# A change to a kernel

A Trainium2 kernel in Tile for eight cores. Each change is traced through the code before it is run; then its result is given, and at the end why.

## The inputs

From the reference program:

~~~python
kernel_name = 'mk_adj_resnorm_d2_adj_r2_4374d4'
_drawn_inputs = setup_float32
def setup_float32(seed: int=0):
    np.random.seed(seed)
    _w = jnp.asarray
    def _rec_inputs():
        import jax
        import jax.numpy as jnp
        _gk = jax.random.key(0)
        x = 7.22e-05 + 1 * jax.random.normal(jax.random.fold_in(_gk, 1), (1354, 512), jnp.float32)
        _a = jax.random.bernoulli(jax.random.fold_in(_gk, 2), 0.0118168, (1354, 1354))
        _a = jnp.logical_or(_a, jnp.eye(1354, dtype=bool))
        _af = _a.astype(jnp.float32)
        _af = _af * jax.random.uniform(jax.random.fold_in(_gk, 3), (1354, 1354), jnp.float32, 0.05, 1)
        adj = _af
        return (x, adj)
    x, adj = _rec_inputs()
    def _L0_gnn_setup():
        import jax, jax.numpy as jnp
        import numpy as np
        N = 4096
        IN_FEATURES = 512
        OUT_FEATURES = 512
        key = jax.random.key(0)
        k_x, k_adj, k_w, k_b = jax.random.split(key, 4)
        x = jax.random.normal(k_x, (N, IN_FEATURES), dtype=jnp.float32)
        adj = jax.random.uniform(k_adj, (N, N), dtype=jnp.float32)
        stdv = 1.0 / np.sqrt(OUT_FEATURES)
        weight = jax.random.uniform(k_w, (IN_FEATURES, OUT_FEATURES), dtype=jnp.float32, minval=-stdv, maxval=stdv)
        bias = jax.random.uniform(k_b, (OUT_FEATURES,), dtype=jnp.float32, minval=-stdv, maxval=stdv)
        return {'x': x, 'adj': adj, 'weight': weight, 'bias': bias}
    _L0_gnn_all = _L0_gnn_setup()
    _L0_gnn_in = {k: v for k, v in _L0_gnn_all.items() if k in ('weight', 'bias')}
    del _L0_gnn_all
    def _L1_gnn_setup():
        import jax, jax.numpy as jnp
        import numpy as np
        N = 4096
        D = 512
        def adjacent_mat(adj):
            adj = adj + jnp.eye(adj.shape[0], dtype=adj.dtype)
            deg = jnp.sum(adj, axis=1)
            dinv = jnp.where(deg > 0, deg ** (-0.5), 0.0).astype(adj.dtype)
            return dinv[:, None] * adj * dinv[None, :]
        key = jax.random.key(0)
        k1, k2 = jax.random.split(key)
        x = jax.random.normal(k1, (N, D), dtype=jnp.float32)
        Coefficient2 = 1e-08 * jnp.ones((N, N), dtype=jnp.float32)
        A = jax.random.uniform(k2, (N, N), dtype=jnp.float32)
        return {'x': x, 'Coefficient2': Coefficient2, 'A': A}
    _L1_gnn_all = _L1_gnn_setup()
    _L1_gnn_in = {k: v for k, v in _L1_gnn_all.items() if k in ()}
    del _L1_gnn_all
    return {'x': x, 'adj': adj, 'L0_gnn_weight': _L0_gnn_in['weight'], 'L0_gnn_bias': _L0_gnn_in['bias']}
def setup_float32(seed=0):
    import zlib
    import numpy as np
    out = dict(_drawn_inputs(seed))
    spreads = {}
    factors = {}
    for name, (base, spread) in spreads.items():
        noise = np.random.default_rng([zlib.crc32(name.encode()), seed]).standard_normal(out[name].shape)
        drawn = base * np.exp(spread * noise) if base else spread * noise
        out[name] = jnp.asarray(drawn.astype(out[name].dtype))
    for name, factor in factors.items():
        out[name] = (out[name] * factor).astype(out[name].dtype)
    return out
def setup_inputs():
    return {k: jnp.asarray(v).astype(jnp.bfloat16) for k, v in setup_float32(0).items()}
~~~

## The kernel

This version passes the check below.

~~~python
import numpy as np
from concourse import mybir
import concourse.bass as bass
from concourse.masks import make_identity
ACT = mybir.ActivationFunctionType
ALU = mybir.AluOpType
AX = mybir.AxisListType
N = 1354
D = 512
H = 256
L = 171
ST = 169
MT = [(0, 128), (128, 43)]
KN = [128] * 10 + [88]
CH = [slice(0, H), slice(H, D)]
def input_shard_spec():
    return {}
def kernel(tc, ins, outs):
    nc = tc.nc
    bf = mybir.dt.bfloat16
    f32 = mybir.dt.float32
    A, x, W, b = ins["adj"], ins["x"], ins["L0_gnn_weight"], ins["L0_gnn_bias"]
    out = outs[0]
    G = [list(range(8))]
    mask_np = np.ones((88, 1), np.float32)
    for R in range(7):
        mask_np[R * 11 + 9] = 0
        mask_np[R * 11 + 10] = 0
    mask_d = nc.inline_tensor(mask_np)
    tmask_np = np.ones((8, 43), np.float32)
    tmask_np[:7, 41:] = 0
    tmask_d = nc.inline_tensor(tmask_np)
    def dram(h, off, dims):
        return bass.AP(tensor=h[:, :].tensor, offset=off, ap=[list(d) for d in dims])
    def sub(t, off, dims):
        a = t[:]
        return bass.AP(tensor=a.tensor, offset=a.offset + off, ap=[list(a.ap[0])] + [list(d) for d in dims])
    with (
        tc.sbuf_pool(name="sb", bufs=1) as sb,
        tc.psum_pool(name="ps", bufs=1) as ps,
    ):
        def pt_bank(shape, dt):
            return ps.tile(shape, dt, name="pt", bufs=3)
        def pu_bank():
            return ps.tile([128, 512], f32, name="pu", bufs=5)
        def pair(nm, dt, w=D):
            return [sb.tile([m, w], dt, name=f"{nm}{i}") for i, (_, m) in enumerate(MT)]
        arow = pair("arow", bf, N)
        xrow = pair("xrow", bf)
        xm = [sb.tile([128, 2, D], bf, name=f"xm{j}") for j in range(4)]
        xt = sb.tile([128, 2, D], bf, name="xt")
        xz = sb.tile([88, D], bf, name="xz")
        acol = sb.tile([128, 10, L], bf, name="acol")
        acolz = sb.tile([88, L], bf, name="acolz")
        ws = [sb.tile([128, 2, D], bf, name=f"ws{j}") for j in range(2)]
        bs = sb.tile([1, D], bf, name="bs")
        mask = sb.tile([88, 1], f32, name="mask")
        tmk = sb.tile([43, 1], f32, name="tmk")
        tmb = sb.tile([43, 1], bf, name="tmb")
        ones = sb.tile([128, 128], bf, name="ones")
        epst = sb.tile([128, 1], f32, name="epst")
        warm = sb.tile([128, 1], f32, name="warm")
        ident = sb.tile([128, 128], bf, name="ident")
        arp = [sb.tile([m, 3, 128], bf, name=f"arp{i}") for i, (_, m) in enumerate(MT)]
        art = sb.tile([128, 10, L], bf, name="art")
        artz = sb.tile([88, L], bf, name="artz")
        asum = sb.tile([128, 10, L], bf, name="asum")
        asumz = sb.tile([88, L], bf, name="asumz")
        ut = sb.tile([128, 4, L], bf, name="ut")
        rsum = sb.tile([128, 2], f32, name="rsum")
        cpart = sb.tile([128, 32], f32, name="cpart")
        junk = sb.tile([43, N], bf, name="junk")
        cpm = sb.tile([128, 8, 2], f32, name="cpm")
        cpt = sb.tile([43, 8, 2], f32, name="cpt")
        dd = sb.tile([128, 2], f32, name="dd")
        dg = sb.tile([128, 2], f32, name="dg")
        dinv = sb.tile([128, 2], f32, name="dinv")
        dhalf = sb.tile([128, 2], f32, name="dhalf")
        x1 = pair("x1", f32)
        zd = pair("zd", f32)
        zr = pair("zr", bf)
        tr = pair("tr", bf)
        orow = pair("or", bf)
        zm = [sb.tile([128, 8, H], bf, name=f"zm{h}") for h in range(2)]
        zt = [sb.tile([128, 2, H], bf, name=f"zt{h}") for h in range(2)]
        zz = [sb.tile([88, H], bf, name=f"zz{h}") for h in range(2)]
        tm = [sb.tile([128, 8, H], bf, name=f"tm{h}") for h in range(2)]
        tt = [sb.tile([128, 2, H], bf, name=f"tt{h}") for h in range(2)]
        tz = [sb.tile([88, H], bf, name=f"tz{h}") for h in range(2)]
        o0 = sb.tile([128, 8, D], bf, name="o0")
        o1 = sb.tile([43, 8, D], bf, name="o1")
        Z = (zm, zt, zz)
        T = (tm, tt, tz)
        shared = [t[:] for t in zm + zt + zz + tm + tt + tz + [o0, o1, cpm, cpt]]
        with (
            tc.collective(replica_groups=G, shared_outs=shared, sems=7) as cc,
            tc.manual_schedule(),
        ):
            xv = x[:1352, :].rearrange("(r l) f -> l r f", r=8)
            nc.sync.dma_start(out=xm[0][:], in_=xv[0:128, 0:2, :])
            pid = nc.sync.partition_id()
            for i, (o, m) in enumerate(MT):
                nc.sync.dma_start(out=arow[i][:], in_=A[bass.ds(pid * ST + o, m), :])
            nc.sync.dma_start(out=tmk[:], in_=tmask_d[bass.ds(pid, 1), :].rearrange("a l -> l a"))
            for j in range(1, 4):
                nc.sync.dma_start(out=xm[j][:], in_=xv[0:128, 2 * j:2 * j + 2, :])
            for k in range(2):
                nc.sync.dma_start(out=xt[:, k, :], in_=dram(x, (128 + 16 * k) * D, [[ST * D, 8], [D, 16], [1, D]]))
            nc.sync.dma_start(out=xz[:], in_=dram(x, 160 * D, [[ST * D, 8], [D, 11], [1, D]]))
            for i, (o, m) in enumerate(MT):
                nc.sync.dma_start(out=xrow[i][:], in_=x[bass.ds(pid * ST + o, m), :])
            for j in range(2):
                nc.sync.dma_start(out=ws[j][:], in_=W[256 * j:256 * j + 256, :].rearrange("(k p) f -> p k f", p=128))
            nc.scalar.dma_start(out=bs[:], in_=b[:].unsqueeze(0))
            nc.scalar.dma_start(out=mask[:], in_=mask_d[:, :])
            nc.vector.memset(ones[:], 1.0)
            nc.vector.memset(epst[:], 1e-5)
            nc.vector.memset(rsum[:], 0.0)
            nc.vector.memset(dd[:], 0.0)
            nc.scalar.activation(warm[:], epst[:], ACT.Sqrt)
            make_identity(nc, ident[:])
            def spin(n, w=None):
                r = ones[:] if w is None else w
                pw = pt_bank([128, 512], f32)
                for _ in range(n):
                    nc.tensor.matmul(pw[:, :r.shape[-1]], lhsT=ones[:], rhs=r, start=True, stop=True)
            spin(40)
            def arT_in(i, q):
                return arow[i][:, ST * q:ST * q + 128] if q < 8 else arp[i][:, q - 8, :KN[q]]
            def perm(i):
                nc.vector.tensor_copy(arp[i][:, 0:2, :].rearrange("p q (r s) -> p q r s", r=8), sub(arow[i], 128, [[16, 2], [ST, 8], [1, 16]]))
                nc.vector.tensor_copy(arp[i][:, 2, 0:88].rearrange("p (r s) -> p r s", r=8), sub(arow[i], 160, [[ST, 8], [1, 11]]))
            perm(0)
            nc.vector.tensor_copy(tmb[:], tmk[:])
            perm(1)
            for gs in ((0, 1, 2), (3, 4, 5)):
                pts = [pt_bank([128, 2, 256], f32) for _ in gs]
                for i, (o, m) in enumerate(MT):
                    for g, pt in zip(gs, pts):
                        for k, q in enumerate((2 * g, 2 * g + 1)):
                            if q < 11:
                                nc.tensor.matmul(pt[:KN[q], k, o:o + m], lhsT=arT_in(i, q), rhs=ident[:m, :m], start=True, stop=True)
                for g, pt in zip(gs, pts):
                    if g == 5:
                        nc.vector.tensor_scalar(artz[:], pt[:88, 0, :L], mask[:], None, op0=ALU.mult)
                    elif g % 2 == 0:
                        nc.scalar.copy(art[:, 2 * g:2 * g + 2, :], pt[:, :, :L])
                    else:
                        nc.vector.tensor_copy(art[:, 2 * g:2 * g + 2, :], pt[:, :, :L])
            pc = pu_bank()
            for i, (o, m) in enumerate(MT):
                for i2, (o2, m2) in enumerate(MT):
                    for S in range(8):
                        cc_ = 16 * i2 + 2 * S + i
                        nc.tensor.matmul(pc[:m2, cc_:cc_ + 1], lhsT=arow[i][:, ST * S + o2:ST * S + o2 + m2],
                                         rhs=(ones[:, 0:1] if i == 0 else tmb[:]), start=True, stop=True)
            nc.scalar.copy(cpart[:, 0:16], pc[:, 0:16])
            nc.scalar.copy(cpart[:43, 16:32], pc[:43, 16:32])
            nc.vector.tensor_reduce(rsum[:, 0:1], arow[0][:], axis=AX.X, op=ALU.add)
            nc.scalar.activation(junk[:], arow[1][:], ACT.Copy, accum_out=rsum[:43, 1:2])
            cc.remote_dma_broadcast_einops(cpm[:], cpart[:, 0:16].rearrange("p (r f) -> p r f", f=2), remote_sem=cc.sems[6], rearrange="R p S f -> S p R f")
            cc.remote_dma_broadcast_einops(cpt[:], cpart[:43, 16:32].rearrange("p (r f) -> p r f", f=2), remote_sem=cc.sems[6], rearrange="R p S f -> S p R f")
            nc.gpsimd.memset(acol[0:1, 0, 0:1], 0.0)
            nc.gpsimd.memset(acol[0:1, 8, 0:1], 0.0)
            av = A[:1352, :].rearrange("(r l) f -> l r f", r=8)
            nc.sync.dma_start(out=acol[:, 0:8, :], in_=av[0:128, :, bass.ds(pid * ST, L)])
            for k in range(2):
                nc.sync.dma_start(out=acol[:, 8 + k, :], in_=A[:1352, :].rearrange("(r l) f -> r l f", r=8)[:, 128 + 16 * k:144 + 16 * k, bass.ds(pid * ST, L)])
            nc.sync.dma_start(out=acolz[:], in_=bass.AP(tensor=A[:, :].tensor, offset=A[160:161, bass.ds(pid * ST, L)].offset, ap=[[ST * N, 8], [N, 11], [1, L]]))
            def AT(q):
                return art[:, q, :] if q < 10 else artz[:]
            def AS(q):
                return asum[:, q, :] if q < 10 else asumz[:]
            def xk(q, ft):
                c = slice(ft * 128, ft * 128 + 128)
                if q < 8:
                    return xm[q // 2][:, q % 2, c]
                return xt[:, q - 8, c] if q < 10 else xz[:, c]
            pu = [pu_bank() for _ in range(4)]
            for q in range(8):
                for ft in range(4):
                    nc.tensor.matmul(pu[ft][:, :L], lhsT=xk(q, ft), rhs=AT(q), start=(q == 0), stop=False)
            for ft in range(4):
                for q in range(8, 11):
                    nc.tensor.matmul(pu[ft][:, :L], lhsT=xk(q, ft), rhs=AT(q), start=False, stop=(q == 10))
                if ft % 2:
                    nc.scalar.copy(ut[:, ft, :], pu[ft][:, :L])
                else:
                    nc.vector.tensor_copy(ut[:, ft, :], pu[ft][:, :L])
            cc.wait_inc(cc.sems[6], 32, acquire=[cpm[:], cpt[:]])
            nc.vector.tensor_reduce(dd[:, 0:1], cpm[:], axis=AX.XY, op=ALU.add)
            nc.vector.tensor_reduce(dd[:43, 1:2], cpt[:], axis=AX.XY, op=ALU.add)
            nc.vector.tensor_tensor(dd[:], dd[:], rsum[:], op=ALU.add)
            nc.vector.tensor_scalar(dd[:], dd[:], 0.5, 1.0, op0=ALU.mult, op1=ALU.add)
            nc.vector.tensor_scalar(dg[:], dd[:], 0.0, None, op0=ALU.is_gt)
            nc.vector.tensor_scalar(dd[:], dd[:], 1e-30, None, op0=ALU.max)
            nc.scalar.activation(dd[:], dd[:], ACT.Sqrt)
            nc.vector.reciprocal(dd[:], dd[:])
            nc.vector.tensor_tensor(dinv[:], dd[:], dg[:], op=ALU.mult)
            nc.vector.tensor_scalar(dhalf[:], dinv[:], 0.5, None, op0=ALU.mult)
            grp = []
            for k in range(2):
                grp.append((pu_bank()[:, 0:H], 0, 128, CH[k]))
            grp.append((pu_bank()[:43, :], 128, 43, slice(0, D)))
            for p, o, m, c in grp:
                nc.tensor.matmul(p, lhsT=ident[:m, :m], rhs=xrow[0 if o == 0 else 1][:, c], start=True, stop=False)
                nc.tensor.matmul(p, lhsT=ones[:1, :m], rhs=bs[:, c], start=False, stop=False)
            for p, o, m, c in grp:
                for ft in range(4):
                    nc.tensor.matmul(p, lhsT=ut[:, ft, o:o + m], rhs=ws[ft // 2][:, ft % 2, c], start=False, stop=(ft == 3))
            hh = [[grp[0][0], grp[1][0]], [grp[2][0][:, c] for c in CH]]
            def ln_small(st, i, m, nm):
                mv = sb.tile([m, 2], f32, name=f"mv{nm}{i}")
                rs = sb.tile([m, 1], f32, name=f"rs{nm}{i}")
                nb = sb.tile([m, 1], f32, name=f"nb{nm}{i}")
                nc.vector.bn_aggr(mv[:], st[:])
                nc.scalar.activation(rs[:], mv[:, 1:2], ACT.Sqrt, bias=epst[:m])
                nc.vector.reciprocal(rs[:], rs[:])
                nc.vector.scalar_tensor_tensor(nb[:], mv[:, 0:1], -1.0, rs[:], op0=ALU.mult, op1=ALU.mult)
                return rs, nb
            lns = []
            for i, (o, m) in enumerate(MT):
                st = sb.tile([m, 2, 6], f32, name=f"sta{i}")
                for k in range(2):
                    nc.vector.bn_stats(st[:, k, :], hh[i][k])
                rs, nb = ln_small(st, i, m, "a")
                lns.append((rs, nb))
                rd = sb.tile([m, 1], f32, name=f"rd{i}")
                nd = sb.tile([m, 1], f32, name=f"nd{i}")
                nc.vector.tensor_tensor(rd[:], rs[:], dinv[:m, i:i + 1], op=ALU.mult)
                nc.vector.tensor_tensor(nd[:], nb[:], dinv[:m, i:i + 1], op=ALU.mult)
                nc.vector.tensor_scalar(zr[i][:, 0:H], hh[i][0], rd[:], nd[:], op0=ALU.mult, op1=ALU.add)
                nc.scalar.activation(zr[i][:, H:D], hh[i][1], ACT.Identity, bias=nd[:], scale=rd[:])
            def send(src, fam, h, sem):
                fm, ft_, fz = fam
                c = CH[h]
                cc.remote_dma_broadcast_einops(fm[h][:], src[0][:, c], remote_sem=sem, repeat="R p f -> S p R f")
                cc.remote_dma_broadcast_einops(ft_[h][:], src[1][0:32, c], remote_sem=sem, repeat="R (q s) f -> S (R s) q f", sizes={"s": 16})
                cc.remote_dma_broadcast_einops(fz[h][:], src[1][32:43, c], remote_sem=sem, repeat="R s f -> S (R s) f")
            def recv(fam, h, sem):
                cc.wait_inc(sem, 48, acquire=[t[h][:] for t in fam])
            def kt(fam, h, q):
                fm, ft_, fz = fam
                return fm[h][:, q, :] if q < 8 else (ft_[h][:, q - 8, :] if q < 10 else fz[h][:])
            for h in range(2):
                send(zr, Z, h, cc.sems[h])
            for h in range(2):
                recv(Z, h, cc.sems[h])
            nc.vector.tensor_tensor(asum[:], art[:], acol[:], op=ALU.add)
            nc.vector.scalar_tensor_tensor(asumz[:], acolz[:], mask[:], artz[:], op0=ALU.mult, op1=ALU.add)
            for i, (o, m) in enumerate(MT):
                nc.scalar.activation(zd[i][:], zr[i][:], ACT.Copy, scale=dinv[:m, i:i + 1])
            for i, (o, m) in enumerate(MT):
                rs, nb = lns[i]
                for k, c in enumerate(CH):
                    nc.scalar.activation(x1[i][:, c], hh[i][k], ACT.Identity, bias=nb[:], scale=rs[:])
            spin(9, xm[0][:, 0, :])
            def mains(p, mat, fam, h):
                for q in range(11):
                    nc.tensor.matmul(p, lhsT=mat(q)[:, 0:128], rhs=kt(fam, h, q), start=(q == 0), stop=(q == 10))
            def tails(mat, fam, h, nm):
                pa = pu_bank()
                sa = sb.tile([128, 2, 43], bf, name=f"sa{nm}{h}")
                pb = pt_bank([43, H], f32)
                for g in range(2):
                    for q in range(11):
                        nc.tensor.matmul(pa[:, g * 64:g * 64 + 43], lhsT=kt(fam, h, q)[:, g * 128:g * 128 + 128], rhs=mat(q)[:, 128:L], start=(q == 0), stop=(q == 10))
                nc.scalar.copy(sa[:], pa[:, 0:128].rearrange("p (g c) -> p g c", g=2)[:, :, 0:43])
                for g in range(2):
                    nc.tensor.matmul(pb[:, g * 128:g * 128 + 128], lhsT=sa[:, g, :], rhs=ident[:], start=True, stop=True)
                return pb
            for h in range(2):
                c = CH[h]
                p2 = pu_bank()
                mains(p2[:, :H], AS, Z, h)
                nc.vector.scalar_tensor_tensor(tr[0][:, c], p2[:, :H], dhalf[:, 0:1], zd[0][:, c], op0=ALU.mult, op1=ALU.add)
                pb = tails(AS, Z, h, "t")
                nc.vector.scalar_tensor_tensor(tr[1][:, c], pb[:], dhalf[:43, 1:2], zd[1][:, c], op0=ALU.mult, op1=ALU.add)
            for h in range(2):
                send(tr, T, h, cc.sems[2 + h])
            for h in range(2):
                recv(T, h, cc.sems[2 + h])
            spin(4, xm[0][:, 0, :])
            py = [pu_bank(), pu_bank()]
            stb = [sb.tile([m, 2, 6], f32, name=f"stb{i}") for i, (_, m) in enumerate(MT)]
            def fin(i, p, h):
                nc.vector.tensor_tensor(x1[i][:, CH[h]], p, x1[i][:, CH[h]], op=ALU.add)
                nc.vector.bn_stats(stb[i][:, h, :], x1[i][:, CH[h]])
            def norm(i, m):
                rs, nb = ln_small(stb[i], i, m, "b")
                nc.scalar.activation(orow[i][:, 0:H], x1[i][:, 0:H], ACT.Identity, bias=nb[:], scale=rs[:])
                nc.vector.tensor_scalar(orow[i][:, H:D], x1[i][:, H:D], rs[:], nb[:], op0=ALU.mult, op1=ALU.add)
            mains(py[0][:, :H], AT, T, 0)
            fin(0, py[0][:, :H], 0)
            pb0 = tails(AT, T, 0, "y")
            mains(py[1][:, :H], AT, T, 1)
            fin(0, py[1][:, :H], 1)
            norm(0, 128)
            fin(1, pb0[:], 0)
            pb1 = tails(AT, T, 1, "y")
            fin(1, pb1[:], 1)
            norm(1, 43)
            cc.remote_dma_broadcast_einops(o0[:], orow[0][:], remote_sem=cc.sems[4], repeat="R p f -> S p R f")
            cc.remote_dma_broadcast_einops(o1[:], orow[1][:], remote_sem=cc.sems[5], repeat="R p f -> S p R f")
            cc.wait_inc(cc.sems[4], 16, acquire=[o0[:]])
            cc.wait_inc(cc.sems[5], 16, acquire=[o1[:]])
        ov = out[:1352, :].rearrange("(r l) f -> l r f", r=8)
        nc.sync.dma_start(out=ov[0:128], in_=o0[:])
        nc.scalar.dma_start(out=ov[128:169], in_=o1[:41])
        nc.sync.dma_start(out=out[1352:1354, :], in_=o1[41:43, 7, :])
~~~

## The check

Each version is built for the chip and then run in the instruction-level simulator with its race detector on. The run must end, and the outputs must be finite and agree with the reference within bounds. A version can fail by a data race, a semaphore race, a deadlock, NaN or inf, wrong values, a read of memory that it has not written, or a refusal by the build. The simulator fills memory that was never written with NaN and refuses most reads of bytes that still belong to an earlier tile. Tile gives a tile its slot at its first write; tiles of one tag take their slots in the order in which the code first writes them, while other ready work may be reordered; a deadlock over slots is found when the kernel is built.

## Change 1, to the kernel above

~~~diff
--- before.py
+++ after.py
@@ -2,6 +2,7 @@
 from concourse import mybir
 import concourse.bass as bass
 from concourse.masks import make_identity
+from concourse.libnrt import PhysicalAddress, get_dma_mask_from_physical, logical_to_physical_core_id
 ACT = mybir.ActivationFunctionType
 ALU = mybir.AluOpType
 AX = mybir.AxisListType
@@ -67,11 +68,12 @@
         asum = sb.tile([128, 10, L], bf, name="asum")
         asumz = sb.tile([88, L], bf, name="asumz")
         ut = sb.tile([128, 4, L], bf, name="ut")
-        rsum = sb.tile([128, 2], f32, name="rsum")
+        one_f = sb.tile([128, 1], f32, name="one_f")
         cpart = sb.tile([128, 32], f32, name="cpart")
         junk = sb.tile([43, N], bf, name="junk")
-        cpm = sb.tile([128, 8, 2], f32, name="cpm")
-        cpt = sb.tile([43, 8, 2], f32, name="cpt")
+        rsum = sb.tile([128, 2], f32, name="rsum")
+        cpx = sb.tile([128, 8, 2], f32, name="cpx")
+        cpy = sb.tile([43, 8, 2], f32, name="cpy")
         dd = sb.tile([128, 2], f32, name="dd")
         dg = sb.tile([128, 2], f32, name="dg")
         dinv = sb.tile([128, 2], f32, name="dinv")
@@ -91,7 +93,7 @@
         o1 = sb.tile([43, 8, D], bf, name="o1")
         Z = (zm, zt, zz)
         T = (tm, tt, tz)
-        shared = [t[:] for t in zm + zt + zz + tm + tt + tz + [o0, o1, cpm, cpt]]
+        shared = [t[:] for t in zm + zt + zz + tm + tt + tz + [o0, o1, cpx, cpy]]
         with (
             tc.collective(replica_groups=G, shared_outs=shared, sems=7) as cc,
             tc.manual_schedule(),
@@ -115,7 +117,7 @@
             nc.scalar.dma_start(out=mask[:], in_=mask_d[:, :])
             nc.vector.memset(ones[:], 1.0)
             nc.vector.memset(epst[:], 1e-5)
-            nc.vector.memset(rsum[:], 0.0)
+            nc.vector.memset(one_f[:], 1.0)
             nc.vector.memset(dd[:], 0.0)
             nc.scalar.activation(warm[:], epst[:], ACT.Sqrt)
             make_identity(nc, ident[:])
@@ -125,6 +127,10 @@
                 for _ in range(n):
                     nc.tensor.matmul(pw[:, :r.shape[-1]], lhsT=ones[:], rhs=r, start=True, stop=True)
             spin(40)
+            def spin2():
+                pw = pu_bank()
+                for _ in range(9):
+                    nc.tensor.matmul(pw[:, 0:128], lhsT=ones[:], rhs=ones[:], start=True, stop=True)
             def arT_in(i, q):
                 return arow[i][:, ST * q:ST * q + 128] if q < 8 else arp[i][:, q - 8, :KN[q]]
             def perm(i):
@@ -140,6 +146,7 @@
                         for k, q in enumerate((2 * g, 2 * g + 1)):
                             if q < 11:
                                 nc.tensor.matmul(pt[:KN[q], k, o:o + m], lhsT=arT_in(i, q), rhs=ident[:m, :m], start=True, stop=True)
+                spin2()
                 for g, pt in zip(gs, pts):
                     if g == 5:
                         nc.vector.tensor_scalar(artz[:], pt[:88, 0, :L], mask[:], None, op0=ALU.mult)
@@ -147,6 +154,21 @@
                         nc.scalar.copy(art[:, 2 * g:2 * g + 2, :], pt[:, :, :L])
                     else:
                         nc.vector.tensor_copy(art[:, 2 * g:2 * g + 2, :], pt[:, :, :L])
+            def AT(q):
+                return art[:, q, :] if q < 10 else artz[:]
+            def AS(q):
+                return asum[:, q, :] if q < 10 else asumz[:]
+            def xk(q, ft):
+                c = slice(ft * 128, ft * 128 + 128)
+                if q < 8:
+                    return xm[q // 2][:, q % 2, c]
+                return xt[:, q - 8, c] if q < 10 else xz[:, c]
+            def u_part(q):
+                for ft in range(4):
+                    nc.tensor.matmul(pu[ft][:, :L], lhsT=xk(q, ft), rhs=AT(q), start=(q == 0), stop=False)
+            pu = [pu_bank() for _ in range(4)]
+            for q in range(4):
+                u_part(q)
             pc = pu_bank()
             for i, (o, m) in enumerate(MT):
                 for i2, (o2, m2) in enumerate(MT):
@@ -158,8 +180,8 @@
             nc.scalar.copy(cpart[:43, 16:32], pc[:43, 16:32])
             nc.vector.tensor_reduce(rsum[:, 0:1], arow[0][:], axis=AX.X, op=ALU.add)
             nc.scalar.activation(junk[:], arow[1][:], ACT.Copy, accum_out=rsum[:43, 1:2])
-            cc.remote_dma_broadcast_einops(cpm[:], cpart[:, 0:16].rearrange("p (r f) -> p r f", f=2), remote_sem=cc.sems[6], rearrange="R p S f -> S p R f")
-            cc.remote_dma_broadcast_einops(cpt[:], cpart[:43, 16:32].rearrange("p (r f) -> p r f", f=2), remote_sem=cc.sems[6], rearrange="R p S f -> S p R f")
+            cc.remote_dma_broadcast_einops(cpx[:], cpart[:, 0:16].rearrange("p (r f) -> p r f", f=2), remote_sem=cc.sems[6], rearrange="R p S f -> S p R f")
+            cc.remote_dma_broadcast_einops(cpy[:], cpart[:43, 16:32].rearrange("p (r f) -> p r f", f=2), remote_sem=cc.sems[6], rearrange="R p S f -> S p R f")
             nc.gpsimd.memset(acol[0:1, 0, 0:1], 0.0)
             nc.gpsimd.memset(acol[0:1, 8, 0:1], 0.0)
             av = A[:1352, :].rearrange("(r l) f -> l r f", r=8)
@@ -167,19 +189,8 @@
             for k in range(2):
                 nc.sync.dma_start(out=acol[:, 8 + k, :], in_=A[:1352, :].rearrange("(r l) f -> r l f", r=8)[:, 128 + 16 * k:144 + 16 * k, bass.ds(pid * ST, L)])
             nc.sync.dma_start(out=acolz[:], in_=bass.AP(tensor=A[:, :].tensor, offset=A[160:161, bass.ds(pid * ST, L)].offset, ap=[[ST * N, 8], [N, 11], [1, L]]))
-            def AT(q):
-                return art[:, q, :] if q < 10 else artz[:]
-            def AS(q):
-                return asum[:, q, :] if q < 10 else asumz[:]
-            def xk(q, ft):
-                c = slice(ft * 128, ft * 128 + 128)
-                if q < 8:
-                    return xm[q // 2][:, q % 2, c]
-                return xt[:, q - 8, c] if q < 10 else xz[:, c]
-            pu = [pu_bank() for _ in range(4)]
-            for q in range(8):
-                for ft in range(4):
-                    nc.tensor.matmul(pu[ft][:, :L], lhsT=xk(q, ft), rhs=AT(q), start=(q == 0), stop=False)
+            for q in range(4, 8):
+                u_part(q)
             for ft in range(4):
                 for q in range(8, 11):
                     nc.tensor.matmul(pu[ft][:, :L], lhsT=xk(q, ft), rhs=AT(q), start=False, stop=(q == 10))
@@ -187,28 +198,52 @@
                     nc.scalar.copy(ut[:, ft, :], pu[ft][:, :L])
                 else:
                     nc.vector.tensor_copy(ut[:, ft, :], pu[ft][:, :L])
-            cc.wait_inc(cc.sems[6], 32, acquire=[cpm[:], cpt[:]])
-            nc.vector.tensor_reduce(dd[:, 0:1], cpm[:], axis=AX.XY, op=ALU.add)
-            nc.vector.tensor_reduce(dd[:43, 1:2], cpt[:], axis=AX.XY, op=ALU.add)
-            nc.vector.tensor_tensor(dd[:], dd[:], rsum[:], op=ALU.add)
-            nc.vector.tensor_scalar(dd[:], dd[:], 0.5, 1.0, op0=ALU.mult, op1=ALU.add)
-            nc.vector.tensor_scalar(dg[:], dd[:], 0.0, None, op0=ALU.is_gt)
-            nc.vector.tensor_scalar(dd[:], dd[:], 1e-30, None, op0=ALU.max)
-            nc.scalar.activation(dd[:], dd[:], ACT.Sqrt)
-            nc.vector.reciprocal(dd[:], dd[:])
-            nc.vector.tensor_tensor(dinv[:], dd[:], dg[:], op=ALU.mult)
-            nc.vector.tensor_scalar(dhalf[:], dinv[:], 0.5, None, op0=ALU.mult)
+            hh = [[], []]
             grp = []
-            for k in range(2):
-                grp.append((pu_bank()[:, 0:H], 0, 128, CH[k]))
-            grp.append((pu_bank()[:43, :], 128, 43, slice(0, D)))
-            for p, o, m, c in grp:
-                nc.tensor.matmul(p, lhsT=ident[:m, :m], rhs=xrow[0 if o == 0 else 1][:, c], start=True, stop=False)
+            for i, (o, m) in enumerate(MT):
+                for k in range(2):
+                    p = pu_bank()[:m, 0:H]
+                    hh[i].append(p)
+                    grp.append((p, i, o, m, CH[k]))
+            for p, i, o, m, c in grp:
+                nc.tensor.matmul(p, lhsT=ident[:m, :m], rhs=xrow[i][:, c], start=True, stop=False)
                 nc.tensor.matmul(p, lhsT=ones[:1, :m], rhs=bs[:, c], start=False, stop=False)
-            for p, o, m, c in grp:
+            for p, i, o, m, c in grp:
                 for ft in range(4):
                     nc.tensor.matmul(p, lhsT=ut[:, ft, o:o + m], rhs=ws[ft // 2][:, ft % 2, c], start=False, stop=(ft == 3))
-            hh = [[grp[0][0], grp[1][0]], [grp[2][0][:, c] for c in CH]]
+            cc.wait_inc(cc.sems[6], 32, acquire=[cpx[:], cpy[:]])
+            nc.vector.tensor_reduce(dd[:, 0:1], cpx[:], axis=AX.XY, op=ALU.add)
+            nc.vector.tensor_reduce(dd[:43, 1:2], cpy[:], axis=AX.XY, op=ALU.add)
+            nc.vector.tensor_tensor(dd[:], dd[:], rsum[:], op=ALU.add)
+            nc.vector.tensor_scalar(dg[:], dd[:], -1.99999988, None, op0=ALU.max)
+            nc.scalar.activation(dg[:], dg[:], ACT.Sqrt, bias=one_f[:], scale=0.5)
+            st = [sb.tile([m, 2, 6], f32, name=f"sta{i}") for i, (_, m) in enumerate(MT)]
+            mv = [sb.tile([m, 2], f32, name=f"mva{i}") for i, (_, m) in enumerate(MT)]
+            rs, nb, rd, nd = [[sb.tile([m, 1], f32, name=f"{nm}a{i}") for i, (_, m) in enumerate(MT)] for nm in ("rs", "nb", "rd", "nd")]
+            def sq(i):
+                nc.vector.bn_aggr(mv[i][:], st[i][:])
+                nc.scalar.activation(rs[i][:], mv[i][:, 1:2], ACT.Sqrt, bias=epst[:MT[i][1]])
+            def zscale(i):
+                m = MT[i][1]
+                nc.vector.reciprocal(rs[i][:], rs[i][:])
+                nc.vector.tensor_tensor(rd[i][:], rs[i][:], dinv[:m, i:i + 1], op=ALU.mult)
+                nc.vector.scalar_tensor_tensor(nd[i][:], mv[i][:, 0:1], -1.0, rd[i][:], op0=ALU.mult, op1=ALU.mult)
+                nc.scalar.activation(zr[i][:, H:D], hh[i][1], ACT.Identity, bias=nd[i][:], scale=rd[i][:])
+                nc.vector.tensor_scalar(zr[i][:, 0:H], hh[i][0], rd[i][:], nd[i][:], op0=ALU.mult, op1=ALU.add)
+            nc.vector.bn_stats(st[0][:, 0, :], hh[0][0])
+            nc.vector.reciprocal(dg[:], dg[:])
+            nc.vector.tensor_scalar(dd[:], dd[:], -2.0, None, op0=ALU.is_gt)
+            nc.vector.bn_stats(st[0][:, 1, :], hh[0][1])
+            sq(0)
+            nc.vector.tensor_tensor(dinv[:], dg[:], dd[:], op=ALU.mult)
+            nc.vector.tensor_scalar(dhalf[:], dinv[:], 0.5, None, op0=ALU.mult)
+            nc.vector.bn_stats(st[1][:, 0, :], hh[1][0])
+            zscale(0)
+            nc.vector.bn_stats(st[1][:, 1, :], hh[1][1])
+            sq(1)
+            nc.vector.scalar_tensor_tensor(nb[0][:], mv[0][:, 0:1], -1.0, rs[0][:], op0=ALU.mult, op1=ALU.mult)
+            zscale(1)
+            nc.vector.scalar_tensor_tensor(nb[1][:], mv[1][:, 0:1], -1.0, rs[1][:], op0=ALU.mult, op1=ALU.mult)
             def ln_small(st, i, m, nm):
                 mv = sb.tile([m, 2], f32, name=f"mv{nm}{i}")
                 rs = sb.tile([m, 1], f32, name=f"rs{nm}{i}")
@@ -218,19 +253,6 @@
                 nc.vector.reciprocal(rs[:], rs[:])
                 nc.vector.scalar_tensor_tensor(nb[:], mv[:, 0:1], -1.0, rs[:], op0=ALU.mult, op1=ALU.mult)
                 return rs, nb
-            lns = []
-            for i, (o, m) in enumerate(MT):
-                st = sb.tile([m, 2, 6], f32, name=f"sta{i}")
-                for k in range(2):
-                    nc.vector.bn_stats(st[:, k, :], hh[i][k])
-                rs, nb = ln_small(st, i, m, "a")
-                lns.append((rs, nb))
-                rd = sb.tile([m, 1], f32, name=f"rd{i}")
-                nd = sb.tile([m, 1], f32, name=f"nd{i}")
-                nc.vector.tensor_tensor(rd[:], rs[:], dinv[:m, i:i + 1], op=ALU.mult)
-                nc.vector.tensor_tensor(nd[:], nb[:], dinv[:m, i:i + 1], op=ALU.mult)
-                nc.vector.tensor_scalar(zr[i][:, 0:H], hh[i][0], rd[:], nd[:], op0=ALU.mult, op1=ALU.add)
-                nc.scalar.activation(zr[i][:, H:D], hh[i][1], ACT.Identity, bias=nd[:], scale=rd[:])
             def send(src, fam, h, sem):
                 fm, ft_, fz = fam
                 c = CH[h]
@@ -251,9 +273,8 @@
             for i, (o, m) in enumerate(MT):
                 nc.scalar.activation(zd[i][:], zr[i][:], ACT.Copy, scale=dinv[:m, i:i + 1])
             for i, (o, m) in enumerate(MT):
-                rs, nb = lns[i]
                 for k, c in enumerate(CH):
-                    nc.scalar.activation(x1[i][:, c], hh[i][k], ACT.Identity, bias=nb[:], scale=rs[:])
+                    nc.scalar.activation(x1[i][:, c], hh[i][k], ACT.Identity, bias=nb[i][:], scale=rs[i][:])
             spin(9, xm[0][:, 0, :])
             def mains(p, mat, fam, h):
                 for q in range(11):
@@ -300,11 +321,19 @@
             pb1 = tails(AT, T, 1, "y")
             fin(1, pb1[:], 1)
             norm(1, 43)
-            cc.remote_dma_broadcast_einops(o0[:], orow[0][:], remote_sem=cc.sems[4], repeat="R p f -> S p R f")
-            cc.remote_dma_broadcast_einops(o1[:], orow[1][:], remote_sem=cc.sems[5], repeat="R p f -> S p R f")
-            cc.wait_inc(cc.sems[4], 16, acquire=[o0[:]])
-            cc.wait_inc(cc.sems[5], 16, acquire=[o1[:]])
-        ov = out[:1352, :].rearrange("(r l) f -> l r f", r=8)
-        nc.sync.dma_start(out=ov[0:128], in_=o0[:])
-        nc.scalar.dma_start(out=ov[128:169], in_=o1[:41])
-        nc.sync.dma_start(out=out[1352:1354, :], in_=o1[41:43, 7, :])
+            for arm in tc.SwitchCoreId([mybir.EngineType.Pool]):
+                rank = arm.logical % 8
+                base = arm.logical - rank
+                phys = [logical_to_physical_core_id(base % 128 + r, arm.node_id_4, trn_type="TRN2") for r in range(8)]
+                masks = [get_dma_mask_from_physical(p, phys[0]) for p in phys]
+                pa = PhysicalAddress.from_phys(phys[0], node_id=arm.node_id_4)
+                for i, dst in enumerate((o0, o1)):
+                    cc.remote_dma(dst[:, rank, :], orow[i][:], remote_sem=cc.sems[4 + i], pid=pa.pnc, routing_id=pa.rid, dma_engine_mask=masks[rank])
+                if rank == 0:
+                    for i, dst in enumerate((o0, o1)):
+                        cc.wait_inc(cc.sems[4 + i], sum(bin(k).count("1") for k in masks), acquire=[dst[:]])
+            ov = out[:1352, :].rearrange("(r l) f -> l r f", r=8)
+            with tc.If(pid == 0):
+                nc.sync.dma_start(out=ov[0:128], in_=o0[:])
+                nc.sync.dma_start(out=ov[128:169], in_=o1[:41])
+                nc.sync.dma_start(out=out[1352:1354, :], in_=o1[41:43, 7, :])
~~~

### Trace

1. The diff, hunk by hunk.
 - Import of `PhysicalAddress`, `get_dma_mask_from_physical`, `logical_to_physical_core_id`.
 - Tiles: `one_f` [128,1] f32 is new; `rsum` keeps its shape [128,2] but is declared later; `cpm`/`cpt` become `cpx`/`cpy`, also in `shared`.
 - `memset(rsum[:], 0.0)` goes; `memset(one_f[:], 1.0)` takes its line.
 - `spin2` takes a `pu` bank, twice.
 - `AT`, `AS`, `xk` move up; `u_part` covers q 0..3 before `pc` and q 4..7 after.
 - `grp` becomes four `pu` banks instead of three; `wait_inc(cc.sems[6], 32)` moves behind their matmuls.
 - The degree chain is rewritten over `dd`, `dg`, `dinv`; the first layer norm becomes `sq`/`zscale`.
 - The final broadcast becomes `cc.remote_dma` to one core, with waits in the rank 0 arm; the output stores go under `tc.If(pid == 0)`.

2. Renames. `cpx` and `cpy` are written by the two broadcasts on `cc.sems[6]`, acquired by `wait_inc(cc.sems[6], 32, acquire=[cpx[:], cpy[:]])`, then reduced. No reader of `cpm` or `cpt` is left, and 32 still covers two broadcasts, against 16 for each single broadcast in the old output waits. Closed by the acquire list.

3. `pu` slots, five of them. In order of first write: spin2 slot 0, spin2 slot 1, `pu[0..3]` slots 2, 3, 4, 0, `pc` slot 1, then the four `grp` banks in slots that `pc` and `pu[ft]` have released. Does a grp bank wait for something behind it? It needs `pc` or a `pu[ft]` released, whose last readers are the `cpart` copies and the copy into `ut[:, ft, :]`, earlier in the code. `pc` needs spin2's second bank, which has only earlier matmuls. Then `p2` and `pa` take slots released by the `ut` copies or by `hh[i][k]`, last read by the x1 activations, which precede `mains`. The next `p2` and the next `pa` take slots released earlier too, `py` takes 0 and 1. Every release lies before its taker, so no slot cycle appears. `pt` with three bufs is untouched: spin2 draws on the other tag.

4. Accumulation in PSUM. `u_part(0)` has start on each of four separate banks; q 1..7 have start False; q 10 stops. `pc`, issued between q 3 and q 4, starts groups in slot 1, another bank. The Trainium skill's PSUM page says a starting matmul clears bits over its own bank and the quadrants it writes, so the four open sums survive. Each new grp tile has its own bank too, so the identity matmul's start at one half of the 43-row tail leaves the other alone.

5. Early reads in `u_part(0..3)`. These need `art[:, 0:4, :]`, written by the g=0 scalar copy and the g=1 vector copy, and `xm[0]`, `xm[1]`, loaded by DMA. All are earlier in the code, and Tile makes the cross-engine waits. The closure's `pu` is assigned before the first call.

6. The removed memset. Which lines now write `rsum`? `nc.vector.tensor_reduce(rsum[:, 0:1], arow[0][:], ...)` writes column 0 on 128 partitions, since `arow[0]` has m=128. `nc.scalar.activation(junk[:], arow[1][:], ACT.Copy, accum_out=rsum[:43, 1:2])` writes column 1 on partitions 0 to 42. Nothing else names `rsum` as an output. So `rsum[43:128, 1]`, 85 words, has no writer, where before the memset gave it 0.0.

7. Is that part read? `nc.vector.tensor_tensor(dd[:], dd[:], rsum[:], op=ALU.add)` takes the whole [128,2] tile. `dd` itself is complete: `memset(dd[:], 0.0)` stays, then column 0 by 128 and column 1 by 43 partitions. The `rsum` operand, however, covers partitions 43 to 127 of column 1. With bufs=1 and a name of its own, `rsum` shares its slot with no other tile that could have left values there; never-written memory is filled with NaN. The read is on every core and every schedule, since no missing order is involved.

8. Does the value stay harmless? If the read went through, `dd[43:,1]` would become NaN, and `dg`, `dinv` and `dhalf` are computed full width on it. Later uses are `dinv[:m, i:i + 1]` with m=43 for i=1, and `dhalf[:43, 1:2]`; column 0 is clean. So the outputs would stay finite. That keeps it from being an output NaN, yet the read of unwritten bytes itself is among the listed failures.

9. Rest of the degree chain. For good lanes: dg = sqrt(0.5·max(s, −1.99999988)+1), its argument at least about 6e-8; reciprocal is finite; `dd > -2` is the old `deg > 0`. `bias=one_f[:]` is a [128,1] operand written by memset. `dhalf` follows `dinv`. Values agree with the old chain.

10. First layer norm. `sq(0)` comes after both `bn_stats` on `st[0]`; `zscale(0)` after `dinv`; `nb[0]` after the reciprocal in `zscale(0)`; `nb[1]` likewise. nd = −mean·rs·dinv, as before. `hh[i][k]` are read by vector and scalar in different banks inside `zscale`: k=1 by scalar, k=0 by vector. All VectorE operations here have at most one PSUM tensor input.

11. Output. Each rank sends `orow[i]` to slice `rank` of `o0`/`o1` on `phys[0]`, the core of rank 0; rank 0 waits on the summed mask bits, acquiring both, and stores under `pid == 0`. The arms of the other ranks have no `wait_inc` on `sems[4]`, `sems[5]`, and the other cores do not read `o0`. What `remote_dma` increments per mask bit, and how `SwitchCoreId` and `If` behave inside `manual_schedule`, lies outside the printed lines; no fault is claimed there. `ov[128:169]` from `o1[:41]` and the last two rows from slot 7 keep their shapes.

12. Weighing. The slots, bank groups, renamed tiles and norm order hold. The certain fault is the add over `rsum[:]` with 85 words that no instruction writes, met mid-kernel and well before the new output path. The forecast is a failure by reading never-written memory.

Verdict before the run: it reads memory that it has not written, or goes out of bounds (chance of passing: 7 in 100).

### Result

The version read memory that it had not written, or went out of bounds.

~~~text
concourse.bass_interp.WorkerFailure: Worker process crashed during simulation: 1 (exit code 1), 2 (exit code 1), 3 (exit code 1), 4 (exit code 1), 5 (exit code 1), 8 (exit code 1)
Worker 1 raised RuntimeError: Attempt to read data for sbuf tensor rsum_134 (id: 38) accessed memory that's partially uninitialized
(The other workers' errors are in this exception's `raised`, and on stderr.)
~~~

## Trying a fix

Step 7 found it: the message names `rsum_134`, and "partially uninitialized" fits the 85 words `rsum[43:128, 1]` under the full-width add into `dd[:]`. A repair can supply their 0.0. The removed memset does so and leaves every later operation as changed.

~~~diff
--- before.py
+++ after.py
@@ -119,4 +119,5 @@
             nc.vector.memset(epst[:], 1e-5)
             nc.vector.memset(one_f[:], 1.0)
+            nc.vector.memset(rsum[:], 0.0)
             nc.vector.memset(dd[:], 0.0)
             nc.scalar.activation(warm[:], epst[:], ACT.Sqrt)
~~~

The memset writes all 256 words of `rsum` before the two row sums overwrite their parts, so the add reads only written bytes and the spare lanes stay finite. No tile or slot is added, and the SBUF total is unchanged. The main remaining risk is the output path, which the first fault may have hidden: the mask-bit count for `cc.remote_dma`, and the stores under `tc.If(pid == 0)`. The rest traces cleanly, so a pass is likely. Chance of passing: 86 in 100.

The patched version passed the check.

The run confirms that with the 85 words written the kernel ends with agreeing outputs, and that no later fault of the output path shows in the simulator; the patched version was not run on a chip. The patch cures the fault by defining the operand of the add. It puts back the one line whose removal made the fault and leaves the rest of the change in place. Cutting the add on column 1 to 43 partitions would be another place.

## Why change 1 failed

The deciding rule is the check's: a VectorE instruction such as this add may read only memory that has been written, whether or not its result is used in those lanes. Before the change, `nc.vector.memset(rsum[:], 0.0)` covered the whole tile, and the two row sums then replaced only their own parts, so the full-tile add was safe.

On a chip the 85 words would hold whatever lay there. They flow into `dd`, `dg`, `dinv` and `dhalf` only in column 1 on the same partitions, and every later use is cut to `dinv[:m, i:i + 1]` with m = 43 or `dhalf[:43, 1:2]`. VectorE lanes are independent per partition by the Trainium skill's Vector page, so by the code only the checker objects; not run on a chip.

The trace in hindsight. The forecast was right. Steps 6 and 7 decided it, and their count of 85 words holds. One detail of step 3 is false: it gives `py` slots 0 and 1, but slots go by first write, and `tails(AT, T, 0, "y")` writes its `pa` before `mains(py[1][:, :H], AT, T, 1)`, so that `pa` takes its slot between `py[0]` and `py[1]`. Each of these slots is still released by earlier code, so the step's conclusion is unchanged. Step 8 correctly kept the stale lanes out of the outputs. Step 11 left `remote_dma`, `SwitchCoreId` and `If` open; the patched version carries the same output path, so the simulator accepts it there, which settles nothing about a chip. Step 3's finding of no slot cycle and step 4's bank groups also stand in the patched version.

To carry over. When a change removes the memset of a tile, list the partitions and columns that each remaining writer covers and compare them with the widest later read, even where the extra lanes are never used.
